# A change to a kernel

A Trainium2 kernel in raw Bass. Each change is traced through the code before it is run; then its result is given, and at the end why.

## The inputs

From the reference program:

~~~python
kernel_name = 'mk_perceiver_d2_seqx_r8_ce5e40'
~~~

The reference program's inputs, by name, type and shape:

~~~text
x: float32 [8, 64, 256]
ctx_2048: float32 [8, 128, 256]
L0_xattn_Wq: float32 [256, 256]
L0_xattn_bq: float32 [256]
L0_xattn_Wkv: float32 [256, 512]
L0_xattn_bkv: float32 [512]
L0_xattn_Wp: float32 [256, 256]
L0_xattn_bp: float32 [256]
L0_attn_Wq: float32 [256, 2048]
L0_attn_Wk: float32 [256, 2048]
L0_attn_Wv: float32 [256, 2048]
L0_attn_Wo: float32 [2048, 256]
L0_attn_lambda_init: float32 [16]
L0_ffn_w_gate: float32 [256, 8]
L0_ffn_w_gate_up: float32 [8, 256, 256]
L0_ffn_w_down: float32 [8, 128, 256]
L0_ffn_w_sh_gate_up: float32 [256, 1024]
L0_ffn_w_sh_down: float32 [512, 256]
L1_xattn_q_w: float32 [256, 2048]
L1_xattn_q_b: float32 [2048]
L1_xattn_k_w: float32 [256, 2048]
L1_xattn_k_b: float32 [2048]
L1_xattn_v_w: float32 [256, 2048]
L1_xattn_v_b: float32 [2048]
L1_xattn_ki_w: float32 [256, 2048]
L1_xattn_ki_b: float32 [2048]
L1_xattn_vi_w: float32 [256, 2048]
L1_xattn_vi_b: float32 [2048]
L1_xattn_o_w: float32 [2048, 256]
L1_xattn_o_b: float32 [256]
L1_xattn_nq_s: float32 [2048]
L1_xattn_nkt_s: float32 [2048]
L1_xattn_nki_s: float32 [2048]
L1_attn_W_latent: float32 [256, 128]
L1_attn_b_latent: float32 [128]
L1_attn_W_d: float32 [256, 2048]
L1_attn_b_d: float32 [2048]
L1_attn_W_proj: float32 [2048, 256]
L1_attn_b_proj: float32 [256]
L1_ffn_Wg: float32 [8, 256]
L1_ffn_w1: float32 [8, 704, 256]
L1_ffn_w3: float32 [8, 704, 256]
L1_ffn_w2: float32 [8, 256, 704]
~~~

## The kernel

This version passes the check below. Parts that the changes do not touch are left out, as marked.

~~~python
from contextlib import ExitStack
import numpy as np
import concourse.bass as bass
from concourse import mybir
ALU = mybir.AluOpType
ACT = mybir.ActivationFunctionType
AX = mybir.AxisListType
F32 = mybir.dt.float32
F32R = mybir.dt.float32r
BF16 = mybir.dt.bfloat16
I16 = mybir.dt.int16
P = 128
D = 256
C2 = D // P
B, T = 8, 64
NT = B * T // P
NTOK = B * T
S = 128
NKT = B
H = 16
HD0 = 16
# ... lines 22 to 27 left out
LN255 = float(np.log(255.0))
RING = 4
SENT = -3.0e38
WA, WB = 768, 512
L0A = (0, 16, 768, 256)
# ... lines 33 to 37 left out
QB, KB, VB, NQ, NK, DB = 0, 16, 32, 48, 64, 80
# ... lines 39 to 50 left out
def build(nc, x_in, ctx_in, w_x0, w_l0a, w_l0f, w_l1p, w_l1x, w_l1a, w_l1f, gates, vecs, rows, ident_in, mask_in, rope_in, rotm_in, wl_in, out):
    with ExitStack() as top:
        def sem(name):
            return top.enter_context(nc.semaphore(name))
        def sb(name, shape, dt=F32, ctx=top):
            return ctx.enter_context(nc.sbuf_tensor(name, shape, dt))
        ps = top.enter_context(nc.psum_tensor("ps", [P, 8, 512], F32))
# ... lines 58 to 67 left out
        ident_bf = sb("ident_bf", [P, P], BF16)
# ... lines 69 to 82 left out
        wb_lo = sb("wb_lo", [P, 2, WB], F32R)
        ctx = sb("ctx", [P, NKT, D])
        soft = sb("soft", [P, 3, 512])
        st, pr = soft[:, 0, :], soft[:, 1:3, :]
        rms = sb("rms", [P, NKT + NT])
        mx = sb("mx", [P, 8])
# ... lines 89 to 94 stand in the diff
        wl = sb("wl", [P, C2, HD])
        wl_hi = sb("wl_hi", [P, C2, HD], F32R)
        wl_lo = sb("wl_lo", [P, C2, HD], F32R)
        loaded = [sem("ctx_loaded"), sem("ident_loaded"), sem("x_loaded"), sem("wkv_loaded"), sem("wqp_loaded"), sem("row_loaded")]
        set_up = sem("set_up")
        passed_pool, passed_pe = sem("passed_pool"), sem("passed_pe")
        ct_t, ct_hi_done, ct_lo_done, wx_split = sem("ct_t"), sem("ct_hi_done"), sem("ct_lo_done"), sem("wx_split")
        consts = sem("consts")
        a_loaded = [sem("a_loaded_0"), sem("a_loaded_1")]
        b_loaded = [sem("b_loaded_0"), sem("b_loaded_1")]
        a_hi, b_hi = sem("a_hi"), sem("b_hi")
        a_split, b_split = sem("a_split"), sem("b_split")
        a_used, b_used = sem("a_used"), sem("b_used")
# ... lines 108 to 114 stand in the diff
        la = {n: sem("la_" + n) for n in ("whi", "wlo", "lt", "lte", "late", "rot", "dve", "kr", "krot", "q", "qe", "s", "se", "sh", "e", "p", "t", "te", "pv", "ohi", "olo")}
        x_ready = sem("x_ready")
        y_done = sem("y_done")
        stored = sem("stored")
        def mm3(o, a, b, start, stop, **kw):
            nc.tensor.matmul(o, a[0], b[0], start=start, stop=False, **kw)
# ... lines 121 to 129 left out
        def apart(eng):
            eng.sem_inc(passed_pool if eng is nc.gpsimd else passed_pe, 1)
        def load_block(sp, n, k, m, src, stage):
            u, a, cols = k % 2, stage[2], stage[2] + stage[3]
            old = not isinstance(n, int) or n >= 2
            if old:
                sp.wait_ge(a_split, n - 1)
                if isinstance(n, int):
                    sp.wait_ge(b_split, n - 1)
            block_of = src[bass.ds(m, 1)].rearrange("a p m -> p (a m)")
            sp.dma_start(raw[:, u, 0:a], block_of[:, 0:a]).then_inc(a_loaded[u], 16)
# ... lines 141 to 150 stand in the diff
        def hi_part(act, part, i, k, stage, stride=2):
            n, u = stride * i + k, k % 2
            old = not isinstance(n, int) or n >= 2
            cols = slice(0, stage[2]) if part == "a" else slice(stage[2], stage[2] + stage[3])
            dst, loaded_, done, used = (wa_hi, a_loaded, a_hi, a_used) if part == "a" else (wb_hi, b_loaded, b_hi, b_used)
            act.wait_ge(loaded_[u], 16 * ((stride // 2) * i + k // 2) + 16)
            if old:
                act.wait_ge(used, n - 1)
            nc.scalar.activation(dst[:, u, 0:cols.stop - cols.start], raw[:, u, cols], ACT.Copy).then_inc(done, 1)
        def lo_part(pool, part, i, k, stage, stride=2):
            n, u = stride * i + k, k % 2
            cols = slice(0, stage[2]) if part == "a" else slice(stage[2], stage[2] + stage[3])
# ... lines 163 to 166 left out
        def next_part(f, eng, i, u, stage, following, lead=1):
            n = 2 * i + u + lead if isinstance(i, int) else 0
            if n < stage[1] or (n == stage[1] and following):
                f(eng, "a", i, stage[0] + u + lead, following if n == stage[1] else stage)
        def peeled(eng, count, step):
            for u in range(2):
                step(0, u)
            with eng.Fori(1, count // 2 - 1) as i:
# ... lines 175 to 178 left out
        def lo_parts(pool, stage, following, lead=1):
            def step(i, u):
                lo_part(pool, "b", i, stage[0] + u, stage)
                next_part(lo_part, pool, i, u, stage, following, lead)
            peeled(pool, stage[1], step)
        LNS = 3
        def ln_dve_stats(dve, n):
# ... lines 186 to 193 left out
            nc.vector.tensor_scalar(vareps[:], mv[:, :, 1], 1e-5, None, ALU.add).then_inc(ln_step, 1)
            dve.wait_ge(ln_pow, n + 1)
            for t in range(NT):
                last = nc.vector.tensor_scalar(xn[:, t, :], x[:, t, :], mv[:, t, 0:1], rstd[:, t:t + 1], ALU.subtract, ALU.mult)
# ... lines 198 to 222 left out
        def ln_act(act, n):
            for j in range(2):
                bank, hi, _ = ln_views(j)
                act.wait_ge(ln_t, 2 * n + j + 1)
                nc.scalar.activation(hi, bank, ACT.Copy).then_inc(ln_hi, 1)
        def twice(off):
            return row[:, off:off + D].unsqueeze(1).broadcast_to([1, 2, D])
        def y_start(off):
            src = twice(off) if off is not None else zero[:, :].broadcast_to([1, 512])
            for k in range(2):
                nc.tensor.matmul(ps[:, 6 + k, :], ones[0:1, :], src, start=True, stop=False, skip_group_check=True)
# ... lines 234 to 239 left out
        def add_y(dve, n, whole):
            for k in range(2):
                dve.wait_ge(*((y_done, n + 1) if k == 0 else whole))
                v = x[:, 2 * k:2 * k + 2, :].rearrange("p t d -> p (t d)")
                nc.vector.tensor_tensor(v, ps[:, 6 + k, :], v, ALU.add).then_inc(x_ready, 1)
            dve.wait_ge(x_ready, 2 * n + 2)
        def flat(ap):
            return ap.rearrange("p a b -> p (a b)")
        mc = ExitStack()
        ct_hi = sb("ct_hi", [P, C2, B * S], F32R, mc)
        ct_lo = sb("ct_lo", [P, C2, B * S], F32R, mc)
        acc = sb("acc", [P, 1536], ctx=mc)
        m0 = ExitStack()
        wx = sb("wx", [P, C2, 1024], ctx=m0)
        wx_hi = sb("wx_hi", [P, C2, 1024], F32R, m0)
        wx_lo = sb("wx_lo", [P, C2, 1024], F32R, m0)
        qf = sb("qf", [P, NT, D], ctx=m0)
        kf = sb("kf", [P, NKT, D], ctx=m0)
        vf = sb("vf", [P, C2, B * S], ctx=m0)
        kres = sb("kres", [P, NKT, D], ctx=m0)
        qs = sb("qs", [P, NT * H], ctx=m0)
        qr = sb("qr", [P, NT * H], ctx=m0)
        ks = sb("ks", [P, NKT * H], ctx=m0)
        kr = sb("kr", [P, NKT * H], ctx=m0)
        vs = sb("vs", [P, C2], ctx=m0)
        vr = sb("vr", [P, C2], ctx=m0)
        q_rep = sb("q_rep", [P, NT, (H + 2) * HW], BF16, m0)
        k_rep = sb("k_rep", [P, NKT, (H + 2) * HW], BF16, m0)
        vti = sb("vti", [P, C2, B * S], BF16, m0)
        vi = sb("vi", [P, NKT, D], BF16, m0)
        qt = sb("qt", [P, 2, NTOK], BF16, m0)
        kt = sb("kt", [P, 2, B * S], BF16, m0)
# ... lines 272 to 279 stand in the diff
        m1 = ExitStack()
        qh = sb("qh", [P, 512], ctx=m1)
        kh = sb("kh", [P, 512], ctx=m1)
        vh = sb("vh", [P, 2, NT, HD], ctx=m1)
        dd = sb("dd", [P, 2, 256], ctx=m1)
        ddt = sb("ddt", [P, 2, P], ctx=m1)
        m1.close()
        m2 = ExitStack()
# ... lines 288 to 298 left out
        m2.close()
        m3 = ExitStack()
        kst = sb("kst", [P, H, B * S], ctx=m3)
        qst = sb("qst", [P, H, NTOK], ctx=m3)
        nqk = sb("nqk", [P, H], ctx=m3)
        m3.close()
        sq = flat(soft[:])
        rq = flat(xn[:, 0:2, :])
        rk = flat(xn[:, 2:4, :]).rearrange("p (g k) -> p g k", g=4)
        m4 = ExitStack()
        qc = sb("qc", [P, B, 2, T], ctx=m4)
        qsn = sb("qsn", [P, B, 2, T], ctx=m4)
# ... lines 311 to 316 left out
        m4.close()
        mc.close()
        mu = ExitStack()
        qn = sb("qn", [P, 2, NTOK], ctx=mu)
        kn = sb("kn", [P, 2, B * S], ctx=mu)
# ... lines 322 to 324 left out
        mu.close()
        def setup_sync(sp):
            sp.dma_start(ctx[:], ctx_in).then_inc(loaded[0], 16)
            sp.dma_start(ident[:], ident_in).then_inc(loaded[1], 16)
            sp.dma_start(wx[:, :, D:3 * D], w_x0[:, :, D:3 * D]).then_inc(loaded[3], 16)
            sp.dma_start(row[:], rows).then_inc(loaded[5], 16)
            sp.dma_start(x[:], x_in).then_inc(loaded[2], 16)
            for k in (0, 3):
                sp.dma_start(wx[:, :, k * D:(k + 1) * D], w_x0[:, :, k * D:(k + 1) * D]).then_inc(loaded[4], 16)
            for dst, src in ((vec, vecs), (mask, mask_in), (rope, rope_in), (gate, gates), (rotm, rotm_in), (wl, wl_in)):
                sp.dma_start(dst[:], src).then_inc(consts, 16)
        CONSTS = 6 * 16
        def clear_idle(eng, buf, signal):
            heads = buf[:, :, 0:H * HW].rearrange("p t (h w) -> p t h w", w=HW)
            eng.memset(heads[:, :, :, 3 * HD0:HW], 0.0).then_inc(signal, 1)
            eng.memset(buf[:, :, H * HW:(H + 2) * HW], 0.0).then_inc(signal, 1)
        def setup_pool(pool):
            nc.gpsimd.memset(ones[:], 1.0).then_inc(set_up, 1)
            nc.gpsimd.memset(zero[:], 0.0).then_inc(set_up, 1)
            nc.gpsimd.memset(neghalf[:], -0.5).then_inc(set_up, 1)
            nc.gpsimd.memset(rnd[:], ROUND).then_inc(set_up, 1)
# ... lines 346 to 353 stand in the diff
            pe.wait_ge(loaded[1], 16)
            for c in range(C2):
                for k in range(NKT):
                    last = nc.tensor.transpose(ps[:, 2 + 2 * c + k // 4, (k % 4) * P:(k % 4 + 1) * P], ctx[:, k, c * P:(c + 1) * P], ident[:])
            last.then_inc(ct_t, 1)
            pe.wait_ge(loaded[5], 16)
# ... lines 360 to 398 left out
        VI_TURN = 1
        def l0x_turn_values(pe):
            pe.wait_ge(x0["vti"], 1)
            for k in range(NKT):
                for c in range(C2):
                    last = nc.tensor.transpose(bank_bf(6 + k // 4)[:, (k % 4) * D + c * P:(k % 4) * D + (c + 1) * P], vti[:, c, k * P:(k + 1) * P], ident_bf[:])
            last.then_inc(x0["vi_t"], 1)
            pe.wait_ge(x0["vi"], 1)
        def l0x_turn(pe, pair, u):
            for t in range(NT):
                nc.tensor.transpose(bank_bf(0)[:, t * P:(t + 1) * P], q_rep[:, t, bass.ds(pair * 2 * HW, P)], ident_bf[:])
# ... lines 410 to 470 stand in the diff
                    last = nc.tensor.transpose(ps[:, 2 + c, t * P:(t + 1) * P], xn[:, t, c * P:(c + 1) * P], ident[:])
            last.then_inc(x0["at_t"], 1)
            y_start(R_BP)
            pe.wait_ge(x0["at_lo"], 1)
            for c in range(C2):
                last = y_add(lambda t: xt(c, t * P, P), (wx_hi[:, c, 3 * D:], wx_lo[:, c, 3 * D:]), c == 1)
            last.then_inc(x0["y"], 1)
        def l0x_pool(pool):
            for k, n in ((2, 1), (0, 2), (3, 3)):
                pool.wait_ge(x0["wx_hi"], n)
                cols = slice(k * D, (k + 1) * D)
                nc.gpsimd.tensor_tensor(wx_lo[:, :, cols], wx[:, :, cols], wx_hi[:, :, cols].bitcast(F32), ALU.subtract).then_inc(wx_split, 1)
            qv = qf[:].rearrange("p t (h e) -> p (t h) e", e=HD0)
            pool.wait_ge(x0["q1"], 1)
# ... lines 485 to 500 stand in the diff
            act.wait_ge(ct_t, 1)
            for c in range(C2):
                last = nc.scalar.activation(ct_hi[:, c, :], flat(ps[:, 2 + 2 * c:4 + 2 * c, :]), ACT.Copy)
            last.then_inc(ct_hi_done, 1)
            act.wait_ge(x0["kb"], 1)
            nc.scalar.activation(kb[:], ps[:, 0, 0:D], ACT.Copy).then_inc(x0["kbe"], 1)
            act.wait_ge(loaded[4], 32)
            for k in (0, 3):
                nc.scalar.activation(wx_hi[:, :, k * D:(k + 1) * D], wx[:, :, k * D:(k + 1) * D], ACT.Copy).then_inc(x0["wx_hi"], 1)
            ln_act(act, 0)
            def values(c):
                act.wait_ge(x0["mm"], (3, 5)[c])
                nc.scalar.activation(vf[:, c, :], flat(ps[:, VBANK[c][0]:VBANK[c][1], :]), ACT.Identity, bias=vec[:, XVB + c:XVB + c + 1]).then_inc(x0["ve"], 1)
            def key_part(r, j, src):
                dst = k_rep[:, 4 * j:4 * j + 4, 0:H * HW].rearrange("p t (h w) -> p t h w", w=HW)[:, :, :, r * HD0:(r + 1) * HD0]
                nc.scalar.activation(dst, src[:, 4 * j:4 * j + 4, :].rearrange("p t (h e) -> p t h e", e=HD0), ACT.Copy).then_inc(x0["k1"] if r == 0 else x0["k2"], 1)
# ... lines 517 to 519 left out
            nc.scalar.activation(flat(qf[:]), flat(ps[:, 0:2, :]), ACT.Copy, scale=0.25).then_inc(x0["qe"], 1)
            for j in range(2):
                act.wait_ge(x0["kd"], j + 1)
                key_part(0, j, kf)
            values(1)
            for j in range(2):
                act.wait_ge(x0["kres"], j + 1)
                key_part(1, j, kres)
# ... lines 528 to 556 stand in the diff
            last.then_inc(x0["at_hi"], 1)
        def l0x_dve(dve):
            c = Count(0)
            step = x0["dve"]
            clear_idle(nc.vector, k_rep, x0["kz"])
            dve.wait_ge(loaded[1], 16)
            nc.vector.tensor_copy(ident_bf[:], ident[:]).then_inc(x0["idbf"], 1)
# ... lines 564 to 566 left out
            for k in range(C2):
                last = nc.vector.tensor_tensor(ct_lo[:, k, :], flat(ps[:, 2 + 2 * k:4 + 2 * k, :]), ct_hi[:, k, :].bitcast(F32), ALU.subtract)
# ... lines 569 to 572 left out
            def amax(src, s):
                nc.vector.tensor_reduce(s, src, AX.X, ALU.max, apply_absolute_value=True).then_inc(step, 1)
                c.up()
            def scale_of(s, r, sem_done):
                dve.wait_ge(step, c.base + c.n)
                nc.vector.tensor_scalar(s, s, 1.0 / 127.0, 1e-8, ALU.mult, ALU.max).then_inc(step, 1)
                dve.wait_ge(step, c.up())
                nc.vector.reciprocal(r, s).then_inc(sem_done, 1)
                if sem_done is step:
                    dve.wait_ge(step, c.up())
            def heads(ap, j):
                return ap[:, 4 * j:4 * j + 4, :].rearrange("p t (h e) -> p (t h) e", e=HD0)
            def per_head(ap, j):
                return ap[:, 4 * H * j:4 * H * (j + 1)].unsqueeze(2).broadcast_to([P, 4 * H, HD0])
            for j in range(2):
                dve.wait_ge(x0["mm"], j + 1)
                dve.wait_ge(x0["kbe"], 1)
                nc.vector.tensor_tensor(kf[:, 4 * j:4 * j + 4, :], ps[:, 2 + 2 * j:4 + 2 * j, :].rearrange("p b (t d) -> p (b t) d", d=D),
                                        kb[:].unsqueeze(1).broadcast_to([P, 4, D]), ALU.add).then_inc(x0["ke"], 1)
# ... lines 592 to 596 left out
            for j in range(2):
                nc.vector.tensor_tensor(heads(kf, j), heads(kf, j), per_head(kr, j), ALU.mult).then_inc(step, 1)
                c.up()
            for j in range(2):
                dve.wait_ge(step, c.n - 1 + j)
                kj = kf[:, 4 * j:4 * j + 4, :].rearrange("p t d -> p (t d)")
                nc.vector.tensor_scalar(kj, kj, ROUND, ROUND, ALU.add, ALU.subtract).then_inc(x0["kint"], 1)
            for j in range(2):
                dve.wait_ge(x0["kint"], j + 1)
                nc.vector.tensor_tensor(heads(kf, j), heads(kf, j), per_head(ks, j), ALU.mult).then_inc(x0["kd"], 1)
            qv = qf[:].rearrange("p t (h e) -> p (t h) e", e=HD0)
            dve.wait_ge(x0["qe"], 1)
            amax(qv, qs[:])
            scale_of(qs[:], qr[:], x0["q1"])
            def key_part(r, j):
                return k_rep[:, 4 * j:4 * j + 4, 0:H * HW].rearrange("p t (h w) -> p t h w", w=HW)[:, :, :, r * HD0:(r + 1) * HD0]
            def by_tile(ap, j):
                return ap[:, 4 * j:4 * j + 4, :].rearrange("p t (h e) -> p t h e", e=HD0)
# ... lines 615 to 619 left out
            for r in range(3):
                for t in range(NT):
                    dst = q_rep[:, t, 0:H * HW].rearrange("p (h w) -> p h w", w=HW)[:, :, r * HD0:(r + 1) * HD0]
                    last = nc.vector.tensor_scalar(dst, qf[:, t, :].rearrange("p (h e) -> p h e", e=HD0), ROUND, ROUND, ALU.add, ALU.subtract)
# ... lines 624 to 631 left out
            for k in range(C2):
                last = nc.vector.tensor_scalar(vf[:, k, :], vf[:, k, :], vr[:, k:k + 1], ROUND, ALU.mult, ALU.add)
            last.then_inc(x0["vr"], 1)
            def turned(pair, u):
                dve.wait_ge(x0["turn"], pair + 1)
                nc.vector.tensor_copy(kt[:, u, :], bank_bf(1)).then_inc(x0["kt"], 1)
            def outputs(pair, u):
                dve.wait_ge(x0["pv"], 8 * pair + 8)
                nc.vector.reciprocal(rs[:], sums[:, u, :]).then_inc(x0["rs"], 1)
                dve.wait_ge(x0["rs"], pair + 1)
                for a in range(2):
# ... lines 643 to 675 stand in the diff
            last.then_inc(x0["at_lo"], 1)
            add_y(dve, 0, (x0["y"], 1))
        N1 = L0A[0]
        def by_batch(ap):
            return ap.rearrange("p (b e k) -> p e b k", e=2, k=T)
        def banks45():
# ... lines 682 to 704 left out
        def l0a_pv(pe, h, u):
# ... lines 706 to 709 left out
            for b in range(B):
# ... lines 711 to 713 left out
            last.then_inc(l0["pv"], 1)
        def l0a_scores(pe, h, u):
# ... lines 716 to 718 left out
            for b in range(B):
# ... lines 720 to 737 left out
        def l0a_pe(pe):
# ... lines 739 to 748 left out
            with pe.Fori(1, H // 2) as i:
# ... lines 750 to 755 left out
        def l0a_pool(pool):
            lo_part(pool, "a", 0, L0A[0], L0A)
            ln_pool(pool, 1)
            lo_part(pool, "a", 0, L0A[0] + 1, L0A)
            lo_parts(pool, L0A, L0F, 2)
        def l0a_act(act):
            hi_part(act, "a", 0, L0A[0], L0A)
            ln_act(act, 1)
            act.wait_ge(l0["lam"], 1)
            nc.scalar.activation(lam[:], ps[:, 3, 0:H], ACT.Exp, scale=-1.0).then_inc(l0["lam"], 1)
            def turned(h):
                act.wait_ge(l0["t"], h + 1)
                nc.scalar.activation(flat(ddt[:]), ps[:, 3, 0:2 * P], ACT.Copy).then_inc(l0["te"], 1)
            def after(h, u):
                act.wait_ge(l0["pv"], h + 1)
                if exists(h, h - 2):
                    act.wait_ge(b_used, h + N1 - 1)
                nc.scalar.activation(by_batch(ot_hi[:, u, 0, :]), banks45(), ACT.Copy).then_inc(l0["ohi"], 1)
            def head(i, u):
# ... lines 775 to 778 left out
                nc.scalar.activation(qh[:], ps[:, 0, :], ACT.Copy).then_inc(l0["qe"], 1)
                act.wait_ge(l0["k"], h + 1)
                nc.scalar.activation(kh[:], ps[:, 1, :], ACT.Copy).then_inc(l0["ke"], 1)
                if exists(h, h - 1):
                    hi_part(act, "b", i, N1 + u - 1, L0A)
                next_part(hi_part, act, i, u, L0A, None)
# ... lines 785 to 787 left out
                nc.scalar.activation(pr[:, u, :], st, ACT.Exp, scale=T ** -0.5).then_inc(l0["e"], 1)
# ... lines 789 to 792 left out
            with act.Fori(1, H // 2 - 1) as i:
# ... lines 794 to 799 left out
            hi_part(act, "b", 0, N1 + H - 1, L0A)
# ... lines 801 to 807 left out
        def l0a_dve(dve):
# ... lines 809 to 811 left out
            for k in range(3):
                if k == 0:
                    nc.vector.tensor_scalar(lam[:], lam[:], 1.0, None, ALU.add).then_inc(l0["dve"], 1)
                elif k == 1:
                    nc.vector.reciprocal(lam[:], lam[:]).then_inc(l0["dve"], 1)
                else:
                    nc.vector.tensor_scalar(lam[:], lam[:], -1.0, None, ALU.mult).then_inc(l0["dve"], 1)
# ... lines 819 to 822 left out
            def head(h, u):
                c = Count(3 + STEPS0 * h)
                dve.wait_ge(a_used, h + N1 + 1)
                if exists(h, h - 2):
                    dve.wait_ge(l0["pv"], h - 1)
                nc.vector.tensor_copy(vh[:, u, :, :].rearrange("p t d -> p (t d)"), ps[:, 2, :]).then_inc(l0["ve"], 1)
                dve.wait_ge(l0["s"], h + 1)
                nc.vector.tensor_tensor(st.rearrange("p (f g k) -> p f g k", f=2, g=4), ps[:, 0:2, 0:256].rearrange("p f (g k) -> p f g k", g=4),
                                        mask[:].unsqueeze(1).unsqueeze(1).broadcast_to([P, 2, 4, T]), ALU.add).then_inc(l0["se"], 1)
                dve.wait_ge(l0["se"], h + 1)
                nc.vector.tensor_reduce(mx[:], groups(st), AX.X, ALU.max).then_inc(l0["dve"], 1)
# ... lines 834 to 836 left out
                nc.vector.tensor_reduce(sm[:], groups(pr[:, u, :]), AX.X, ALU.add).then_inc(l0["dve"], 1)
# ... lines 838 to 840 left out
                nc.vector.tensor_scalar(rc[:, 4:8], rc[:, 4:8], lam[:, bass.ds(h, 1)], None, ALU.mult).then_inc(l0["dve"], 1)
                dve.wait_ge(l0["dve"], c.up())
                nc.vector.tensor_tensor(groups(pr[:, u, :]), groups(pr[:, u, :]), wide(rc[:], 8, T), ALU.mult).then_inc(l0["dve"], 1)
                dve.wait_ge(l0["dve"], c.up())
                assert c.n == STEPS0
                nc.vector.tensor_tensor(dd[:, u, :], pr[:, u, 0:256], pr[:, u, 256:512], ALU.add).then_inc(l0["d"], 1)
# ... lines 847 to 850 left out
            with dve.Fori(1, H // 2) as i:
# ... lines 852 to 861 left out
        def route_act(act, k):
            if k == 0:
                act.wait_ge(consts, CONSTS)
                nc.scalar.activation(gate_hi[:].rearrange("p a b e -> p (a b e)"), gate[:].rearrange("p a b e -> p (a b e)"), ACT.Copy).then_inc(ff["ghi"], 1)
            act.wait_ge(ff["shift"], k + 1)
            nc.scalar.activation(sh[:], sh[:], ACT.Exp).then_inc(ff["e"], 1)
        def route_dve(dve, k):
# ... lines 869 to 888 left out
            nc.vector.tensor_tensor(sel[:], sel[:], sh[:], ALU.mult).then_inc(step, 1)
            dve.wait_ge(step, c.up())
            nc.vector.tensor_reduce(ssum[:], sel[:], AX.X, ALU.add).then_inc(step, 1)
# ... lines 892 to 895 left out
            nc.vector.tensor_tensor(comb[:, 0:8, :].rearrange("p e t -> p t e"), sel[:], wide(ssum[:], NT, 8), ALU.mult).then_inc(ff["comb"], 1)
# ... lines 897 to 904 left out
        def ffn_down(m, u, bank, r0, r1, first, final):
            for t in range(NT):
                o = (h_hi[r0:r1, u, t * P:(t + 1) * P], h_lo[r0:r1, u, t * P:(t + 1) * P])
                last = mm3(ps[:, bank + t // 2, (t % 2) * D:(t % 2 + 1) * D], o, wb(u, 0, D, r0, r1),
                           first and t % 2 == 0, final and t % 2 == 1, skip_group_check=True)
# ... lines 910 to 915 left out
        def ffn_act_hi(act, m, u, nb_used):
            act.wait_ge(ff["h"], m + 1)
            if nb_used is not None:
                act.wait_ge(b_used, nb_used)
            nc.scalar.activation(h_hi[:, u, :], hh[:, u, :], ACT.Copy).then_inc(ff["hhi"], 1)
        def ffn_dve(dve, n, m, u, old):
# ... lines 922 to 925 left out
            nc.vector.tensor_tensor(hh[:, u, :], sg[:, u, :], ps[:, 2 * u + 1, :], ALU.mult).then_inc(ff["h"], 1)
            dve.wait_ge(ff["hhi"], m + 1)
            nc.vector.tensor_tensor(h_lo[:, u, :], hh[:, u, :], h_hi[:, u, :].bitcast(F32), ALU.subtract).then_inc(ff["hlo"], 1)
        def ffn_add(dve, bank, expert, used, xstep):
            dve.wait_ge(b_used, used)
            for t in range(NT):
                last = nc.vector.scalar_tensor_tensor(x[:, t, :], ps[:, bank + t // 2, (t % 2) * D:(t % 2 + 1) * D],
                                                      comb[:, bass.ds(expert, 1), t], x[:, t, :], ALU.mult, ALU.add)
# ... lines 934 to 936 left out
        def l0f_pe(pe):
# ... lines 938 to 953 left out
            with pe.Fori(1, CH0 // 2) as i:
# ... lines 955 to 1007 left out
        def proj_keys(act, m):
# ... lines 1009 to 1011 left out
            nc.scalar.activation(sq[:, 0:1024], kst[:, bass.ds(m, 1), :].rearrange("p a n -> p (a n)"), ACT.Square).then_inc(l1["sqk"], 1)
        def proj_act(act, i, u):
# ... lines 1014 to 1019 left out
            nc.scalar.activation(sq[:, 1024:1536], ps[:, 4 + u, :], ACT.Square, bias=vec[:, bass.ds(m + QB, 1)]).then_inc(l1["sqq"], 1)
            if exists(m, m - 1):
                proj_keys(act, m - 1)
        def proj_acc(dve, m):
            dve.wait_ge(l1["sqk"], m + 1)
            nc.vector.tensor_tensor(acc[:, 0:1024], acc[:, 0:1024], sq[:, 0:1024], ALU.add).then_inc(l1["acck"], 1)
            dve.wait_ge(l1["acck"], m + 1)
        def proj_dve(dve, m, u):
            dve.wait_ge(l1["sqq"], m + 1)
            nc.vector.tensor_scalar(qst[:, bass.ds(m, 1), :].rearrange("p a n -> p (a n)"), ps[:, 4 + u, :], vec[:, bass.ds(m + QB, 1)], nqk[:, bass.ds(m, 1)],
                                    ALU.add, ALU.mult).then_inc(l1["qst"], 1)
# ... lines 1031 to 1033 left out
            nc.vector.tensor_scalar(kst[:, bass.ds(m, 1), :].rearrange("p a n -> p (a n)"), flat(ps[:, 2 * u:2 * u + 2, :]), vec[:, bass.ds(m + KB, 1)], None, ALU.add).then_inc(l1["kst"], 1)
# ... lines 1035 to 1069 left out
        def out_x(pe, h, u):
            pe.wait_ge(l1["olo"], h + 1)
            pe.wait_ge(b_split, h + NX + 1)
            y_add(lambda t: (ot_hi[:, u, 0, t * P:(t + 1) * P], ot_lo[:, u, 0, t * P:(t + 1) * P]), wb(u, 0, D), h is H - 1).then_inc(b_used, 1)
        def within(m):
            return not isinstance(m, int) or 0 <= m < H
        def l1x_pe(pe):
# ... lines 1077 to 1095 left out
            def turn(m, u):
# ... lines 1097 to 1121 left out
        def l1x_pool(pool):
# ... lines 1123 to 1125 left out
            nc.gpsimd.tensor_tensor(nqk[:], vec[:, NQ:NQ + H], vec[:, NK:NK + H], ALU.mult).then_inc(l1["nqk"], 1)
            def proj(i, u):
# ... lines 1128 to 1131 left out
                nc.gpsimd.tensor_tensor(acc[:, 1024:1536], acc[:, 1024:1536], sq[:, 1024:1536], ALU.add).then_inc(l1["accq"], 1)
# ... lines 1133 to 1140 left out
            nc.gpsimd.tensor_tensor(rms[:], rms[:], neghalf[:, 0:1].broadcast_to([P, NKT + NT]), ALU.pow).then_inc(l1["var"], 1)
            pool.wait_ge(l1["rk"], 1)
            def head(m, u):
                if exists(m, m - 2):
                    pool.wait_ge(l1["s"], m - 1)
                nc.gpsimd.tensor_tensor(qn[:, u, :], qst[:, bass.ds(m, 1), :].rearrange("p a n -> p (a n)"), rq, ALU.mult).then_inc(l1["qn"], 1)
            def turn(i, u):
# ... lines 1148 to 1159 left out
        def l1x_act(act):
# ... lines 1161 to 1169 left out
            nc.scalar.activation(rq, ps[:, 4, :], ACT.Copy).then_inc(l1["rk"], 1)
            def exps(m, u):
# ... lines 1172 to 1174 left out
                nc.scalar.activation(pr[:, u, :], st, ACT.Exp, scale=HD ** -0.5).then_inc(l1["e"], 1)
            def turned(h):
                act.wait_ge(l1["t"], h + 1)
                nc.scalar.activation(flat(ptx[:]), ps[:, 2, :], ACT.Copy).then_inc(l1["te"], 1)
            def mixed(h):
# ... lines 1180 to 1182 left out
                nc.scalar.activation(flat(u_hi[:]), flat(ps[:, 3:5, :]), ACT.Copy).then_inc(l1["uhi"], 1)
            def outs(h, u):
# ... lines 1185 to 1187 left out
                nc.scalar.activation(ot_hi[:, u, 0, :], ps[:, 5, :], ACT.Identity, bias=vec[:, bass.ds(h + VB, 1)]).then_inc(l1["ohi"], 1)
            def keys(m, u):
                if exists(m, m - 2):
                    act.wait_ge(l1["s"], m - 1)
                nc.scalar.activation(kn[:, u, :], kst[:, bass.ds(m, 1), :].rearrange("p a n -> p (a n)"), ACT.Copy).then_inc(l1["kn"], 1)
            def turn(i, k):
# ... lines 1194 to 1212 left out
            for u in range(5):
                turn(H // 2 - 1, u)
        STEPS1 = 3
        def l1x_dve(dve):
# ... lines 1217 to 1221 left out
            with dve.Fori(1, H // 2) as i:
# ... lines 1223 to 1226 left out
            nc.vector.tensor_scalar(rms[:], ps[:, 2, 0:NKT + NT], 1.0 / (H * HD), 1e-6, ALU.mult, ALU.add).then_inc(l1["var"], 1)
            dve.wait_ge(l1["var"], 2)
            nc.vector.tensor_tensor(acc[:].rearrange("p (t n) -> p t n", n=P), ident[:].unsqueeze(1).broadcast_to([P, NKT + NT, P]),
                                    rms[:].unsqueeze(2).broadcast_to([P, NKT + NT, P]), ALU.mult).then_inc(l1["diag"], 1)
# ... lines 1231 to 1236 left out
            def scores(m, u):
                c = Count(STEPS1 * m)
                dve.wait_ge(l1["s"], m + 1)
                nc.vector.tensor_tensor(st, ps[:, u, :], rk.rearrange("p g k -> p (g k)"), ALU.mult).then_inc(l1["se"], 1)
                dve.wait_ge(l1["se"], m + 1)
                nc.vector.tensor_reduce(mx[:, 0:4], groups(st, 4), AX.X, ALU.max).then_inc(l1["dve"], 1)
                dve.wait_ge(l1["dve"], c.up())
                nc.vector.tensor_tensor(groups(st, 4), groups(st, 4), wide(mx[:, 0:4], 4, S), ALU.subtract).then_inc(l1["sh"], 1)
            def weights(m, u):
                c = Count(STEPS1 * m + 1)
                dve.wait_ge(l1["e"], m + 1)
                nc.vector.tensor_reduce(sm[:, 0:4], groups(pr[:, u, :], 4), AX.X, ALU.add).then_inc(l1["dve"], 1)
# ... lines 1249 to 1251 left out
                nc.vector.tensor_tensor(groups(pr[:, u, :], 4), groups(pr[:, u, :], 4), wide(rc[:, 0:4], 4, S), ALU.mult).then_inc(l1["p"], 1)
            def mixed(h):
                dve.wait_ge(l1["uhi"], h + 1)
                nc.vector.tensor_tensor(flat(u_lo[:]), flat(ps[:, 3:5, :]), flat(u_hi[:]).bitcast(F32), ALU.subtract).then_inc(l1["ulo"], 1)
            def outs(h, u):
                dve.wait_ge(l1["ohi"], h + 1)
                nc.vector.scalar_tensor_tensor(ot_lo[:, u, 0, :], ps[:, 5, :], vec[:, bass.ds(h + VB, 1)], ot_hi[:, u, 0, :].bitcast(F32), ALU.add, ALU.subtract).then_inc(l1["olo"], 1)
            def turn(m, u):
# ... lines 1260 to 1267 left out
            for m in range(4):
                turn(m, m % 2)
            with dve.Fori(2, H // 2) as i:
                for u in range(2):
                    turn(2 * i + u, u)
            for m in range(H, H + 3):
                turn(m, m % 2)
# ... lines 1275 to 1284 left out
        def l1a_scores(pe, j):
# ... lines 1286 to 1289 left out
            for b in range(B):
# ... lines 1291 to 1301 left out
        def l1a_pv(pe, j, u):
# ... lines 1303 to 1306 left out
            for b in range(B):
                k0 = T * (b % 2)
                last = nc.tensor.matmul(ps[:, 4 + b % 2, (b // 2) * P:(b // 2 + 1) * P], lat[k0:k0 + T, b // 2, :], dtl[k0:k0 + T, b // 2, :], start=True, stop=True)
            last.then_inc(la["pv"], 1)
# ... lines 1311 to 1328 left out
        def l1a_pe(pe):
# ... lines 1330 to 1349 left out
            with pe.Fori(1, H // 4) as i:
# ... lines 1351 to 1364 left out
        def l1a_act(act):
            ln_act(act, 4)
            nc.scalar.activation(flat(wl_hi[:]), flat(wl[:]), ACT.Copy).then_inc(la["whi"], 1)
            act.wait_ge(la["lt"], 1)
            nc.scalar.activation(lt[:], ps[:, 0, :], ACT.Identity, bias=vec[:, LB:LB + 1]).then_inc(la["lte"], 1)
            act.wait_ge(la["lt"], 2)
            nc.scalar.activation(lat[:].rearrange("p t d -> p (t d)"), ps[:, 1, :], ACT.Copy).then_inc(la["late"], 1)
            def after(j, u):
                act.wait_ge(la["t"], j + 1)
                nc.scalar.activation(flat(dtl[:]), ps[:, 2, :], ACT.Copy).then_inc(la["te"], 1)
                act.wait_ge(la["pv"], j + 1)
                if exists(j, j - 2):
                    act.wait_ge(b_used, j + NA - 1)
                for a in range(2):
                    last = nc.scalar.activation(by_batch(ot_hi[:, u, a, :]), banks45f(a), ACT.Copy)
                last.then_inc(la["ohi"], 1)
            def step(i, u):
# ... lines 1382 to 1388 left out
                nc.scalar.activation(pr[:, u, :], st, ACT.Exp, scale=HD ** -0.5).then_inc(la["e"], 1)
# ... lines 1390 to 1393 left out
        def l1a_dve(dve):
            ln_dve(dve, 4)
            dve.wait_ge(la["whi"], 1)
            nc.vector.tensor_tensor(flat(wl_lo[:]), flat(wl[:]), flat(wl_hi[:]).bitcast(F32), ALU.subtract).then_inc(la["wlo"], 1)
            rc_, rs_ = (rope[:, k, :].unsqueeze(1).broadcast_to([P, B, T]) for k in range(2))
# ... lines 1399 to 1401 left out
            nc.vector.tensor_tensor(by(lcos[:]), by(lt[:]), rc_, ALU.mult).then_inc(la["dve"], 1)
            dve.wait_ge(la["rot"], 1)
            nc.vector.tensor_tensor(by(lsin[:]), by(ps[:, 2, :]), rs_, ALU.mult).then_inc(la["dve"], 1)
# ... lines 1405 to 1408 left out
            def queries(j):
                if exists(j, j - 1):
                    dve.wait_ge(la["s"], j)
                for a in range(2):
                    dve.wait_ge(la["q"] if a == 0 else a_used, j + 1 if a == 0 else j + NA + 1)
                    bias = vec[:, bass.ds(2 * j + (DB + a), 1)]
                    nc.vector.scalar_tensor_tensor(qc[:, :, a, :], by(ps[:, a, :]), bias, rc_, ALU.add, ALU.mult)
                    last = nc.vector.scalar_tensor_tensor(qsn[:, :, a, :], by(ps[:, a, :]), bias, rs_, ALU.add, ALU.mult)
# ... lines 1417 to 1423 left out
            def step(j, u):
# ... lines 1425 to 1429 left out
                nc.vector.tensor_tensor(groups(st), groups(ps[:, 3, :]), mask[:].unsqueeze(1).broadcast_to([P, 8, T]), ALU.add).then_inc(la["se"], 1)
                dve.wait_ge(la["se"], j + 1)
                nc.vector.tensor_reduce(mx[:], groups(st), AX.X, ALU.max).then_inc(la["dve"], 1)
# ... lines 1433 to 1435 left out
                nc.vector.tensor_reduce(sm[:], groups(pr[:, u, :]), AX.X, ALU.add).then_inc(la["dve"], 1)
# ... lines 1437 to 1440 left out
                nc.vector.tensor_tensor(groups(pr[:, u, :]), groups(pr[:, u, :]), wide(rc[:], 8, T), ALU.mult).then_inc(la["p"], 1)
            for u in range(2):
                step(u, u)
            with dve.Fori(1, H // 4) as i:
# ... lines 1445 to 1455 left out
        def l1f_pe(pe):
# ... lines 1457 to 1459 left out
            def down(i, k):
                m, u, pair = 2 * CH1 * i + CH0 + k, k % 2, k // CH1
                pe.wait_ge(ff["hlo"], m + 1)
                pe.wait_ge(b_split, m + (NF - CH0) + 1)
                for e, r0, r1, first, final in experts_of(k % CH1):
                    if first:
                        pe.wait_ge(ff["ev"], 4 * i + 2 * pair + e + (CH0 - 1))
                    last = ffn_down(m, u, 4 + 2 * e, r0, r1, first, final)
                last.then_inc(b_used, 1)
            with pe.Fori(0, 2) as i:
# ... lines 1470 to 1475 left out
        def l1f_pool(pool):
            ln_pool(pool, 5)
            with pool.Fori(0, 2) as i:
# ... lines 1479 to 1484 left out
        def l1f_act(act):
            ln_act(act, 5)
            route_act(act, 1)
            with act.Fori(0, 2) as i:
# ... lines 1489 to 1497 left out
        def l1f_dve(dve):
# ... lines 1499 to 1501 left out
            with dve.Fori(0, 2) as i:
# ... lines 1503 to 1505 left out
                    if (k - 1) % CH1 == CH1 // 2 or (k and k % CH1 == 0):
                        e = 2 * (k // CH1) if k % CH1 else 2 * (k // CH1) - 1
                        ffn_add(dve, 4 + 2 * (e % 2), 4 * i + e, m + (NF - CH0), 4 * i + e + (CH0 + 1))
                ffn_add(dve, 6, 4 * i + 3, 2 * CH1 * i + 2 * CH1 + NF, 4 * i + 3 + (CH0 + 1))
        block = top.enter_context(nc.Block())
        @block.sync
# ... lines 1512 to 1518 stand in the diff
        @block.gpsimd
        def _(pool):
# ... lines 1521 to 1526 stand in the diff
            l1a_pool(pool)
            l1f_pool(pool)
        @block.scalar
        def _(act):
            l0x_act(act)
# ... lines 1532 to 1552 left out
def kernel(**inputs):
# ... lines 1554 to 1609 left out
    return r.results[0]["x_out"].reshape(B, T, D)
~~~

## The check

Each version is built for the chip and then run in the instruction-level simulator with its race detector on. The run must end, and the outputs must be finite and agree with the reference within bounds. A version can fail by a data race, a semaphore race, a deadlock, NaN or inf, wrong values, a read of memory that it has not written, or a refusal by the build. The simulator fills memory that was never written with NaN and refuses most reads of bytes that still belong to an earlier tile.

## Change 1, to the kernel above

~~~diff
--- before.py
+++ after.py
@@ -89,6 +89,9 @@
         sm = sb("sm", [P, 8])
         rc = sb("rc", [P, 8])
         lam = sb("lam", [P, H])
+        mo = ExitStack()
+        pti = sb("pti", [P, RING, B * S], I16, mo)
+        mo.close()
         ot_hi = sb("ot_hi", [P, 2, 2, 512], F32R)
         ot_lo = sb("ot_lo", [P, 2, 2, 512], F32R)
         rotm = sb("rotm", [P, P])
@@ -108,7 +111,8 @@
         ln_step, ln_pow, ln_xn, ln_t, ln_hi, ln_lo = (sem(n) for n in ("ln_step", "ln_pow", "ln_xn", "ln_t", "ln_hi", "ln_lo"))
         x0 = {n: sem("x0_" + n) for n in (
             "wx_hi", "kz", "kb", "kbe", "wk_lo", "mm", "qe", "ke", "ve", "dve", "q1", "q2", "vr", "qrep", "kint", "kd", "k1", "kres", "k2", "krep", "idbf", "vti", "vi_t", "vi",
-            "turn", "qt", "kt", "s", "nm", "nb", "e", "t", "pt_dve", "pt_act", "pv", "rs", "out", "y", "at_t", "at_hi", "at_lo")}
+            "turn", "qt", "kt", "s", "nm", "nb", "e", "pt", "pv", "rs", "out", "y", "at_t", "at_hi", "at_lo")}
+        turned_in = [sem("x0_turned_in_%d" % r) for r in range(RING)]
         l0 = {n: sem("l0_" + n) for n in ("lam", "q", "k", "qe", "ke", "ve", "s", "se", "dve", "sh", "e", "d", "t", "te", "pv", "ohi", "olo")}
         ff = {n: sem("ff_" + n) for n in ("lg", "dve", "shift", "e", "comb", "ghi", "glo", "g", "sg", "h", "hhi", "hlo", "ev")}
         l1 = {n: sem("l1_" + n) for n in ("acc0", "nqk", "sqq", "kst", "qst", "sqk", "acck", "accq", "ms", "var", "rk", "diag", "placed", "qn", "kn", "s", "se", "dve", "sh", "e", "p", "t", "te", "u", "uhi", "ulo", "ohi", "olo")}
@@ -141,10 +145,11 @@
             if old:
                 sp.wait_ge(b_split, n - 1)
             sp.dma_start(raw[:, u, a:cols], block_of[:, a:cols]).then_inc(b_loaded[u], 16)
-        def load_stage(sp, src, stage):
+        def load_first(sp, src, stage):
+            for u in range(2):
+                load_block(sp, stage[0] + u, u, u, src, stage)
+        def load_rest(sp, src, stage):
             first, count = stage[0], stage[1]
-            for u in range(2):
-                load_block(sp, first + u, u, u, src, stage)
             with sp.Fori(1, count // 2) as i:
                 for u in range(2):
                     load_block(sp, 2 * i + (first + u), u, 2 * i + u, src, stage)
@@ -272,8 +277,8 @@
         ei = flat(kres[:]).bitcast(I16).rearrange("p (r n) -> p r n", r=RING)
         pt = flat(vf[:]).bitcast(BF16).rearrange("p (r n) -> p r n", r=RING)
         kb = sb("kb", [P, D], ctx=m0)
-        nm = sb("nm", [P, 2], ctx=m0)
-        nb = sb("nb", [P, 2], ctx=m0)
+        nm = sb("nm", [P, 3], ctx=m0)
+        nb = sb("nb", [P, 3], ctx=m0)
         sums = sb("sums", [P, 2, 8], ctx=m0)
         rs = sb("rs", [P, 8], ctx=m0)
         m0.close()
@@ -346,8 +351,6 @@
             clear_idle(nc.gpsimd, q_rep, set_up)
         def bank_bf(b):
             return ps[:, b, :].bitcast(BF16)
-        def bank_i16(b):
-            return ps[:, b, :].bitcast(I16)
         VBANK = ((6, 8), (2, 4))
         def l0x_pe_before(pe):
             pe.wait_ge(loaded[0], 16)
@@ -410,61 +413,42 @@
             for t in range(NKT):
                 last = nc.tensor.transpose(bank_bf(1)[:, t * P:(t + 1) * P], k_rep[:, t, bass.ds(pair * 2 * HW, P)], ident_bf[:])
             last.then_inc(x0["turn"], 1)
-        TL, VL, TURN, OUT = 2, 4, 2, 3
-        EV_ACT = tuple(r for r in range(16) if r % 2 == 0)
-        def shared(i, m, mine, sem_mine, sem_other):
-            q, r = divmod(m, 16)
-            if r in mine:
-                return sem_mine, (i + q) * len(mine) + len([a for a in mine if a <= r])
-            return sem_other, (i + q) * (16 - len(mine)) + len([a for a in range(r + 1) if a not in mine])
-        def copied(i, m):
-            return shared(i, m, EV_ACT, x0["pt_act"], x0["pt_dve"])
+        UNITS, VL, TURN, OUT = NT * H, 5, 2, 4
+        def slot(m):
+            return flat(ps[:, 2 + 2 * (m % 3):4 + 2 * (m % 3), :])
         def exists(i, n):
             return not isinstance(i, int) or n >= 0
-        def l0x_pe_unit(pe, i, m, live=True):
-            n, k, a, t = 16 * i + m, m % 8, (m % 8) // 4, m % 4
-            pair, u = 2 * i + m // 8, (m // 8) % 2
-            if live:
+        def l0x_pe_unit(pe, n):
+            k, a, t, pair, u = n % 8, (n % 8) // 4, n % 4, n // 8, (n // 8) % 2
+            if n < UNITS:
                 if k == 0:
                     pe.wait_ge(x0["qt"], pair + 1)
                     pe.wait_ge(x0["kt"], pair + 1)
-                if exists(i, n - 2):
-                    pe.wait_ge(x0["e"], n - 1)
+                if n >= 3:
+                    pe.wait_ge(x0["e"], n - 2)
                 for j in range(2):
-                    last = nc.tensor.matmul(ps[:, 2 + 2 * (m % 2) + j, :], qt[64 * a:64 * a + 48, u, t * P:(t + 1) * P],
+                    last = nc.tensor.matmul(slot(n)[:, j * 512:(j + 1) * 512], qt[64 * a:64 * a + 48, u, t * P:(t + 1) * P],
                                             kt[64 * a:64 * a + 48, u, j * 512:(j + 1) * 512], start=True, stop=True)
                 last.then_inc(x0["s"], 1)
-            if exists(i, n - TL) and (live or m < TL):
-                pe.wait_ge(x0["e"], n - TL + 1)
-                if exists(i, n - TL - 2):
-                    pe.wait_ge(*copied(i, m - TL - 2))
+            if k == TURN + 1 and pair + 1 < H // 2:
+                pe.wait_ge(x0["qt"], pair + 2)
+            if n >= VL:
+                q, kp = divmod(n - VL, 8)
+                if kp == 0 and q > 0:
+                    pe.wait_ge(x0["out"], q)
+                pe.wait_ge(x0["pt"], n - VL + 1)
                 for kk in range(NKT):
-                    last = nc.tensor.transpose(bank_bf(6 + (m - TL) % 2)[:, kk * P:(kk + 1) * P], ei[:, (m - TL) % RING, kk * P:(kk + 1) * P].bitcast(BF16), ident_bf[:])
-                last.then_inc(x0["t"], 1)
-            if exists(i, n - VL):
-                q, kp = divmod(m - VL, 8)
-                if kp == 0 and exists(i, n - VL - 1):
-                    pe.wait_ge(x0["out"], 2 * i + q)
-                if live and k == TURN + 1:
-                    pe.wait_ge(x0["qt"], pair + 2)
-                pe.wait_ge(*copied(i, m - VL))
-                for kk in range(NKT):
-                    last = nc.tensor.matmul(ps[:, 0, 256 + 16 * kp:272 + 16 * kp], pt[:, (m - VL) % RING, kk * P:(kk + 1) * P],
-                                            vi[:, kk, bass.ds((2 * i + q) * 32 + (kp // 4) * HD0, HD0)], start=kk == 0, stop=kk == NKT - 1)
+                    last = nc.tensor.matmul(ps[:, 0, 256 + 16 * kp:272 + 16 * kp], pt[:, (n - VL) % RING, kk * P:(kk + 1) * P],
+                                            vi[:, kk, q * 32 + (kp // 4) * HD0:q * 32 + (kp // 4) * HD0 + HD0], start=kk == 0, stop=kk == NKT - 1)
                 last.then_inc(x0["pv"], 1)
-            if live and k == TURN:
+            if k == TURN and pair + 1 < H // 2:
                 l0x_turn(pe, pair + 1, 1 - u)
         def l0x_pe(pe):
             l0x_pe_before(pe)
-            for m in range(16):
-                l0x_pe_unit(pe, 0, m)
-                if m == VI_TURN:
+            for n in range(UNITS + VL):
+                l0x_pe_unit(pe, n)
+                if n == VI_TURN:
                     l0x_turn_values(pe)
-            with pe.Fori(1, 4) as i:
-                for m in range(16):
-                    l0x_pe_unit(pe, i, m)
-            for m in range(VL):
-                l0x_pe_unit(pe, 4, m, live=False)
             pe.wait_ge(x0["out"], 8)
             for c in range(C2):
                 for t in range(NT):
@@ -485,16 +469,23 @@
             nc.gpsimd.tensor_tensor(qv, qv, qr[:].unsqueeze(2).broadcast_to([P, NT * H, HD0]), ALU.mult).then_inc(x0["q2"], 1)
             pool.wait_ge(x0["vr"], 1)
             nc.gpsimd.tensor_tensor(flat(vti[:]), flat(vf[:]), rnd[:, :].broadcast_to([P, C2 * B * S]), ALU.subtract).then_inc(x0["vti"], 1)
-        def l0x_copy_pt(eng, i, m):
-            n = 16 * i + m
-            act = m % 16 in EV_ACT
-            eng.wait_ge(x0["t"], n + 1)
-            if exists(i, n - RING):
-                eng.wait_ge(x0["pv"], n - RING + 1)
-            if act:
-                nc.scalar.activation(pt[:, m % RING, :], bank_i16(6 + m % 2), ACT.Copy).then_inc(x0["pt_act"], 1)
-            else:
-                nc.vector.tensor_copy(pt[:, m % RING, :], bank_i16(6 + m % 2)).then_inc(x0["pt_dve"], 1)
+        def l0x_pool_units(pool):
+            def unit(n):
+                r = n % RING
+                pool.wait_ge(turned_in[r], (n // RING + 1) * 16)
+                if n >= RING:
+                    pool.wait_ge(x0["pv"], n - RING + 1)
+                nc.gpsimd.tensor_copy(pt[:, r, :], pti[:, r, :]).then_inc(x0["pt"], 1)
+            pool.wait_ge(x0["vti"], 1)
+            for n in range(UNITS):
+                unit(n)
+        def l0x_sync(sp):
+            for n in range(UNITS):
+                r = n % RING
+                sp.wait_ge(x0["e"], n + 1)
+                if n >= RING:
+                    sp.wait_ge(x0["pt"], n - RING + 1)
+                sp.dma_start_transpose(pti[:, r, :].rearrange("p (k q) -> p k q", q=P), ei[:, r, :]).then_inc(turned_in[r], 16)
         def l0x_act(act):
             act.wait_ge(loaded[3], 16)
             nc.scalar.activation(wx_hi[:, :, D:3 * D], wx[:, :, D:3 * D], ACT.Copy).then_inc(x0["wx_hi"], 1)
@@ -528,29 +519,21 @@
             def turned(pair, u):
                 act.wait_ge(x0["turn"], pair + 1)
                 nc.scalar.activation(qt[:, u, :], bank_bf(0)[:, 0:NTOK], ACT.Copy).then_inc(x0["qt"], 1)
-            def unit(i, m, live=True):
-                n, k, pair, u = 16 * i + m, m % 8, 2 * i + m // 8, (m // 8) % 2
-                if live:
-                    act.wait_ge(x0["nb"], n + 1)
-                    if exists(i, n - RING):
-                        act.wait_ge(x0["t"], n - RING + 1)
-                    if k == 0 and exists(i, n - 16):
-                        act.wait_ge(x0["out"], pair - 1)
-                    col = (m % 4) * H + (m % 8) // 4
-                    nc.scalar.activation(ei[:, m % RING, :], flat(ps[:, 2 + 2 * (m % 2):4 + 2 * (m % 2), :]), ACT.Exp, bias=nb[:, m % 2:m % 2 + 1],
-                                         scale=qs[:, bass.ds(2 * pair + col, 1)], accum_out=sums[:, u, k:k + 1]).then_inc(x0["e"], 1)
-                if live and k == TURN:
+            def unit(n):
+                k, pair, u = n % 8, n // 8, (n // 8) % 2
+                act.wait_ge(x0["nb"], n + 1)
+                if n >= RING:
+                    act.wait_ge(turned_in[n % RING], (n // RING) * 16)
+                if k == 0 and n >= 16:
+                    act.wait_ge(x0["out"], pair - 1)
+                col = 2 * pair + (n % 4) * H + k // 4
+                nc.scalar.activation(ei[:, n % RING, :], slot(n), ACT.Exp, bias=nb[:, n % 3:n % 3 + 1],
+                                     scale=qs[:, col:col + 1], accum_out=sums[:, u, k:k + 1]).then_inc(x0["e"], 1)
+                if k == TURN and pair + 1 < H // 2:
                     turned(pair + 1, 1 - u)
-                if (m - TL) % 16 in EV_ACT and exists(i, n - TL) and (live or m < TL):
-                    l0x_copy_pt(act, i, m - TL)
             turned(0, 0)
-            for m in range(16):
-                unit(0, m)
-            with act.Fori(1, 4) as i:
-                for m in range(16):
-                    unit(i, m)
-            for m in range(TL):
-                unit(4, m, live=False)
+            for n in range(UNITS):
+                unit(n)
             act.wait_ge(x0["at_t"], 1)
             for c in range(C2):
                 last = nc.scalar.activation(xt_hi[:, c, :], ps[:, 2 + c, :], ACT.Copy, scale=vs[:, c:c + 1])
@@ -643,33 +626,26 @@
                     last = nc.vector.tensor_tensor(xn[:, :, bass.ds(32 * pair + HD0 * a, HD0)], ps[:, 0, 256 + 64 * a:320 + 64 * a].rearrange("p (t e) -> p t e", t=NT),
                                                    rs[:, 4 * a:4 * a + 4].unsqueeze(2).broadcast_to([P, NT, HD0]), ALU.mult)
                 last.then_inc(x0["out"], 1)
-            def unit(i, m, live=True):
-                n, k, pair, u = 16 * i + m, m % 8, 2 * i + m // 8, (m // 8) % 2
-                if live:
+            def unit(n):
+                k, pair, u = n % 8, n // 8, (n // 8) % 2
+                if n < UNITS:
                     dve.wait_ge(x0["s"], n + 1)
-                    nc.vector.tensor_reduce(nm[:, m % 2:m % 2 + 1], flat(ps[:, 2 + 2 * (m % 2):4 + 2 * (m % 2), :]), AX.X, ALU.max, negate=True).then_inc(x0["nm"], 1)
+                    nc.vector.tensor_reduce(nm[:, n % 3:n % 3 + 1], slot(n), AX.X, ALU.max, negate=True).then_inc(x0["nm"], 1)
                     dve.wait_ge(x0["nm"], n + 1)
-                    if exists(i, n - 2):
-                        dve.wait_ge(x0["e"], n - 1)
-                    col = (m % 4) * H + (m % 8) // 4
-                    nc.vector.tensor_scalar(nb[:, m % 2:m % 2 + 1], nm[:, m % 2:m % 2 + 1], qs[:, bass.ds(2 * pair + col, 1)], LN255, ALU.mult, ALU.add).then_inc(x0["nb"], 1)
-                if k == OUT and exists(i, n - 8):
+                    if n >= 3:
+                        dve.wait_ge(x0["e"], n - 2)
+                    col = 2 * pair + (n % 4) * H + k // 4
+                    nc.vector.tensor_scalar(nb[:, n % 3:n % 3 + 1], nm[:, n % 3:n % 3 + 1], qs[:, col:col + 1], LN255, ALU.mult, ALU.add).then_inc(x0["nb"], 1)
+                if k == OUT and pair > 0:
                     outputs(pair - 1, 1 - u)
-                if (m - TL) % 16 not in EV_ACT and exists(i, n - TL) and (live or m < TL):
-                    l0x_copy_pt(dve, i, m - TL)
-                if live and k == TURN:
+                if k == TURN and pair + 1 < H // 2:
                     turned(pair + 1, 1 - u)
             turned(0, 0)
-            for m in range(16):
-                unit(0, m)
-                if m == VI_TURN:
+            for n in range(UNITS + OUT + 1):
+                unit(n)
+                if n == VI_TURN:
                     dve.wait_ge(x0["vi_t"], 1)
                     nc.vector.tensor_copy(vi[:].rearrange("p k d -> p (k d)"), flat(ps[:, 6:8, :]).bitcast(BF16)).then_inc(x0["vi"], 1)
-            with dve.Fori(1, 4) as i:
-                for m in range(16):
-                    unit(i, m)
-            for m in range(OUT + 1):
-                unit(4, m, live=False)
             dve.wait_ge(x0["at_hi"], 1)
             for k in range(C2):
                 last = nc.vector.scalar_tensor_tensor(xt_lo[:, k, :], ps[:, 2 + k, :], vs[:, k:k + 1], xt_hi[:, k, :].bitcast(F32), ALU.mult, ALU.subtract)
@@ -1512,7 +1488,10 @@
         def _(sp):
             setup_sync(sp)
             for src, stage in zip((w_l0a, w_l0f, w_l1p, w_l1x, w_l1a, w_l1f)[:6], (L0A, L0F, L1P, L1X, L1A, L1F)):
-                load_stage(sp, src, stage)
+                load_first(sp, src, stage)
+                if stage is L0A:
+                    l0x_sync(sp)
+                load_rest(sp, src, stage)
             sp.wait_ge(ff["ev"], CH0 + E1)
             sp.dma_start(out, x[:]).then_inc(stored, 16)
             sp.wait_ge(stored, 16)
@@ -1521,6 +1500,7 @@
             setup_pool(pool)
             ln_pool(pool, 0)
             l0x_pool(pool)
+            l0x_pool_units(pool)
             l0a_pool(pool)
             l0f_pool(pool)
             l1x_pool(pool)
~~~

### Trace

1. The hunks in order, without judgement.
 - SBUF: `pti` `[P, RING, B * S]` I16 in a stack `mo` closed at once, before `ot_hi`.
 - Semaphores: `t`, `pt_dve`, `pt_act` go; `pt` and four `turned_in` come.
 - `load_stage` splits into `load_first` and `load_rest`.
 - `nm`, `nb` grow from 2 to 3 columns.
 - `bank_i16` goes.
 - PE: three score slots over banks 2-7, no PE transposes of `ei`, lag VL=5, all 64 units unrolled.
 - Pool: `l0x_pool_units` copies `pti` to `pt`.
 - SP: `l0x_sync` issues DMA transposes from `ei` to `pti`.
 - ACT and DVE: units unrolled, PSUM copies dropped, OUT=4.
 - SP and Pool blocks call the new parts.

2. Does `pti` share bytes with something live? `pti` is 4·1024·2 = 8192 bytes per partition. `ot_hi` is 2·2·512·4 = 8192, so after `mo.close()` it takes that place. The printed writers of `ot_hi` are in l0a and later. The last reader of `pti` is Pool copy 63, which brings `pt` to 64. PE waits for that before PV 63, DVE's `outputs(7, 1)` waits for `pv` 64, PE then waits for `out` 8, and l0a's results follow. ACT writes `ot_hi` only after `l0["pv"]`. If a left-out line made another early buffer a view of `ot_hi`, it is not visible. The overlap closes.

3. Are the slots of `ei` safe? ACT writes `ei[:, n % RING, :]` after `act.wait_ge(turned_in[n % RING], (n // RING) * 16)`. For n=4 this is `turned_in[0]` ≥ 16, transpose 0 finished. For n=33 it is `turned_in[1]` ≥ 128, eight transposes of slot 1 (1, 5, ..., 29). For n=63 it is `turned_in[3]` ≥ 240, fifteen of them. SP reads after `sp.wait_ge(x0["e"], n + 1)`. Units 0-3 write over the `kres` bytes, and ACT waits `nb` first, which DVE issues after its key work.

4. Could two DMAs in flight share one semaphore? The Trainium skill's DMA page warns that partial completions of a later DMA can fill an earlier wait. DMA n+4 needs `e` ≥ n+5, and that exponential needed all 16 increments of DMA n. At most one is in flight per `turned_in[r]`, so every wait means full completion.

5. Slots of `pti` and `pt`. SP writes `pti` slot r for n≥4 after `sp.wait_ge(x0["pt"], n - RING + 1)`, so copy n-4 has read it. Pool waits `turned_in[r]` ≥ (n//4+1)·16: 16 at n=0, 256 at n=63. Before overwriting `pt` it waits `pv` ≥ n-3, which covers PV n-4. `pt` lies on `vf`, whose last reader is Pool's own `vti`; `pool.wait_ge(x0["vti"], 1)` orders all eight cores, so program order is not relied on.

6. Is the transpose legal and is its layout right? It is issued from SP with a 2-byte type, 128 partitions, SBUF destination, slots starting 2048 bytes apart. No other transposing stream is printed, so the two-stream corruption in the DMA page does not apply; load DMAs beside it are plain. The old PE code put `ei[q, kk*P + p]` at `[p, kk*P + q]`. The view `"p (k q) -> p k q"` is 128 by 8 by 128 against a 128 by 1024 source, which fits the same block layout. The method's exact shape check is not printed; that leaves some doubt. Partition stays in dim 0.

7. Is the Pool copy legal? Both operands are SBUF. Integers up to 255 are exact in BF16, as with the former ACT and DVE copies from I16. Nothing puts PSUM on Pool.

8. PSUM slots. Unit n uses banks 2+2·(n%3). PE waits `e` ≥ n-2 for n≥3, so exponential n-3 is done, and that followed `nb` n-2, hence reduce n-3. For n=3 the wait is `e` ≥ 1 and banks 2-3 are free. Unit 2 takes banks 6-7, which also hold the value transposes: PE calls `l0x_turn_values` after n=1 and ends with `pe.wait_ge(x0["vi"], 1)`, so DVE has emptied them. Earlier tenants: values(0) in banks 6-7 is behind `ve`, `vr` and `vti`; values(1) in banks 2-3 is behind ACT's `qt` 1.

9. Bank 0 holds PV columns 256-383 and the query turn in the first 256 words. For pair p, PE turns at n=8p+2 after PV 8p-3. At n=8p+3 it waits `qt` p+2 before PV, so ACT has left the bank. DVE `outputs(p-1)` waits `pv` 8p, which PE reaches at n=8p+4. At n=8p+5, kp=0 and q=p, so PE waits `out` p before touching bank 0; the scores issued ahead use other banks. No two engines meet in bank 0. Bank 1: the next turn follows PE's `kt` wait at k=0.

10. `nm` and `nb`. Reduce n writes `nm[n%3]`; `s` n+1 implies `e` n-2, hence tensor_scalar n-3 finished. `nb` n is written after `dve.wait_ge(x0["e"], n - 2)`, so ACT has read the old column. The same-engine read of `nm` waits on `nm`. `sums[:, u, k]` at n=16 waits `out` 1; at n=56, pair 7, `out` 6. These match the two-deep buffer.

11. Is there a cycle? At n=12 DVE waits `pv` 8: PE step 12 needs `e` 10 for its scores and `pt` 8 for PV 7. DVE has already issued `nb` 13, so `e` 10 comes. `pt` 8 needs DMA 7, `e` 8, `pt` 4 and `pv` 4, all earlier. At ACT n=10, `turned(2, 0)` waits `turn` 3; PE step 10 needs `e` 8 and `pt` 6, both before it. Initial trip: DVE after unit 1 waits `vi_t`, PE after unit 1 waits `vti` from Pool's earlier work.

12. The tail. PE runs n to 68, PV 59-63 in the last five trips. DVE runs to n=68, where k=4, pair=8, giving `outputs(7, 1)`, and pair 7 used u=1. The `pair + 1 < H // 2` guards stop a turn of pair 8 on PE, ACT and DVE alike. PE then waits `out` 8, so banks 2-3 and 6-7 are free for the final transposes and `y_start`.

13. SP order. `load_first` for L0A issues blocks 0 and 1 without old waits, then the transposes, then `load_rest`. Later stages keep their previous block sequence. Pool's split of L0A starts later, yet ACT's matching work is also behind its own units, and nothing in l0x waits on those splits. Space grows by 8 bytes or padding in `m0`; two more semaphores are net added.

14. Forecast: no fault was found. The riskiest new access is the DMA transpose reading `ei` while ACT reuses the slot; it closes with `act.wait_ge(turned_in[n % RING], (n // RING) * 16)`. The remaining doubt is the builder's acceptance of the transpose's three-dimensional destination. The version is expected to pass.

Verdict before the run: it passes the check (chance of passing: 77 in 100).

### Result

The version passed the check. It also gave the right result on a Trainium2 chip.

## Why change 1 passed

A near version failed with a data race:

~~~text
RaceCondition: Single-core race (core 0)
WRITE(vf) without proper synchronization with prior op READ(vf) which is Pool instruction #17, but this WRITE is only synchronized with Pool instructions through #16.
Prior Instruction I-561 :  PL TensorTensor wait:S[x0_vr]>=1 out=[dt.bfloat16@vti_set:[[2048, 128], [1, 2048]]] in=[dt.float32@vf_set:[[2048, 128], [1, 2048]], dt.float32@rnd_set:[[1, 128], [0, 2048]]] op=AluOpType.subtract  update:S[x0_vti]++1
Current Instruction I-563 :  PL TensorCopy wait:S[x0_turned_in_0]>=16 out=[dt.bfloat16@vf_set:[[4096, 128], [1, 1024]]] in=[dt.int16@pti_set:[[4096, 128], [1, 1024]]]  update:S[x0_pt]++1
~~~

From that version to this one:

~~~diff
--- before.py
+++ after.py
@@ -431,10 +431,10 @@
                                             kt[64 * a:64 * a + 48, u, j * 512:(j + 1) * 512], start=True, stop=True)
                 last.then_inc(x0["s"], 1)
+            if k == TURN + 1 and pair + 1 < H // 2:
+                pe.wait_ge(x0["qt"], pair + 2)
             if n >= VL:
                 q, kp = divmod(n - VL, 8)
                 if kp == 0 and q > 0:
                     pe.wait_ge(x0["out"], q)
-                if k == TURN + 1 and pair + 2 <= H // 2:
-                    pe.wait_ge(x0["qt"], pair + 2)
                 pe.wait_ge(x0["pt"], n - VL + 1)
                 for kk in range(NKT):
@@ -477,4 +477,5 @@
                     pool.wait_ge(x0["pv"], n - RING + 1)
                 nc.gpsimd.tensor_copy(pt[:, r, :], pti[:, r, :]).then_inc(x0["pt"], 1)
+            pool.wait_ge(x0["vti"], 1)
             for n in range(UNITS):
                 unit(n)
~~~

The tight place is the first write of `pt`. It is a BF16 view of `vf`, and just before it on the same Pool queue `vti` is computed by reading all of `vf`.

The first copy's own waits do not cover that read. `turned_in[0]` follows DMA 0, which follows `e` 1, `nb` 1 and `s` 1. PE reaches score unit 0 before `l0x_turn_values` waits on `vti`, so the chain can complete without it. For n below `RING` no `pv` wait applies.

The line that closes this is `pool.wait_ge(x0["vti"], 1)` ahead of the unit loop. The near version lacked it. Its message names exactly this pair: I-561 reads `vf`, I-563 writes it waiting only on `x0_turned_in_0`, and order is known only through Pool instruction #16.

The deciding rule is the message's: queue order on Pool does not order a write after an earlier read. The Trainium skill likewise says that a completion semaphore, not program order, separates consecutive Pool instructions whose partitions cross cores. Both operands here start at partition 0, so each core would reuse its own partitions; whether the chip would come to harm without the wait is unclear, and no chip run of the near version is shown.

The trace in hindsight. Step 5 decided it: it names `pt` on `vf`, the `vti` read and the wait between them. 

Step 3 is thin on the `kres` bytes: "which DVE issues after its key work" speaks of issue, and the last printed reader is ACT's own `key_part(1, j, kres)`. Step 2 rests partly on unseen lines. Step 8 leaves out banks 4-5, which `kf`'s bias add read before unit 1. Step 14 ranks `ei` reuse above the `vf` overlap that the near version broke.

The result settles step 6's doubt over the transpose's three-dimensional destination.

To carry over. When a change moves a buffer's writer to the Pool engine and the buffer is a view of bytes that an earlier Pool instruction reads, look for a wait on that reader's completion semaphore before the first write, and check whether the writer's other waits really depend on it.
